# A change to a kernel

A Trainium2 kernel in raw Bass. Each change is traced through the code before it is run; then its result is given, and at the end why.

## The inputs

From the reference program:

~~~python
kernel_name = 'mk_vit_tower_d1_tok_img1024_r4_d382f7'
~~~

The reference program's inputs, by name, type and shape:

~~~text
x: float32 [16, 3, 96, 96]
L0_tok_W: float32 [256, 768]
L0_tok_b: float32 [256]
L0_attn_ln1_w: float32 [256]
L0_attn_ln1_b: float32 [256]
L0_attn_ln2_w: float32 [256]
L0_attn_ln2_b: float32 [256]
L0_attn_att_tmk: float32 [1, 1, 256]
L0_attn_att_tmv: float32 [1, 1, 256]
L0_attn_att_tmr: float32 [1, 1, 256]
L0_attn_time_decay: float32 [256]
L0_attn_time_first: float32 [256]
L0_attn_Wk: float32 [256, 256]
L0_attn_Wv: float32 [256, 256]
L0_attn_Wr: float32 [256, 256]
L0_attn_Wo: float32 [256, 256]
L0_attn_ffn_tmk: float32 [1, 1, 256]
L0_attn_ffn_tmr: float32 [1, 1, 256]
L0_attn_Wkey: float32 [1024, 256]
L0_attn_Wrec: float32 [256, 256]
L0_attn_Wval: float32 [256, 1024]
L0_ffn_w_gate: float32 [768, 256]
L0_ffn_w_up: float32 [768, 256]
L0_ffn_w_down: float32 [256, 768]
~~~

## The kernel

This version passes the check below. Parts that the changes do not touch are left out, as marked.

~~~python
import concourse.bass as bass
from concourse import mybir
from contextlib import ExitStack
P = 128
D = 256
FB = D // P
IMGS, TOK = 16, 36
NT = IMGS * TOK
PATCH = 3 * 16 * 16
PK = PATCH // P
WARM = 7
WARM_WKV = 9
WARM3 = 3
WARM4, WARM5, WARM6 = 3, 12, 6
PIECES = 6
CH = 2
CI = IMGS // CH
CT = NT // CH
TP = TOK + 1
HK = 1024 // P
FF = 768
FK = FF // P
EMB = 3
POOLED = (4, 5)
UP_EARLY = 2
QB = 32
ACT_SQ = (8, 7)
NQB = FF * D // P // QB
LN_EPS = 1e-5
NEG = -1e38
GAIN_TOP = 1e18
RND = 1.5 * 2.0 ** 23
WTOP = 1024.0
QMAX = 32767.0
TINY = 1e-12
VECS = ["L0_tok_b", "L0_attn_ln1_w", "L0_attn_ln1_b", "L0_attn_ln2_w", "L0_attn_ln2_b", "L0_attn_att_tmk",
        "L0_attn_att_tmv", "L0_attn_att_tmr", "L0_attn_time_decay", "L0_attn_time_first", "L0_attn_ffn_tmk",
        "L0_attn_ffn_tmr"]
def build(nc, patches_d, vecs_d, wtok_d, wk_d, wv_d, wr_d, wo_d, wrec_d, wkey_d, wval_d, wgate_d, wup_d,
# ... lines 40 to 42 left out
    ALU = mybir.AluOpType
    ACT = mybir.ActivationFunctionType
    AX = mybir.AxisListType
    ctx = ExitStack()
    with ctx:
        def sb(name, *shape, dtype=fp32):
            return ctx.enter_context(nc.sbuf_tensor(name, list(shape), dtype))
        def sem(name):
            return ctx.enter_context(nc.semaphore(name))
# ... lines 52 to 65 left out
        tok_b, ln1_w, ln1_b, ln2_w, ln2_b, tmk, tmv, tmr, decay, first, ftmk, ftmr = (
            vecs[:, i, :] for i in range(len(VECS)))
# ... lines 68 to 90 left out
        hn = sb("hn", P, CH, FB * CI, TP)
        dm, xk, xv, xr, tmp = (sb(n, P, CH, FB, CT) for n in ("dm", "xk", "xv", "xr", "tmp"))
        PT = FB * IMGS * TP
        arena = sb("arena", P, 12 * PT)
        def padded(i, n=1):
            return arena[:, i * PT:(i + n) * PT].rearrange("p (c i t) -> p c i t", c=CH, t=TP)
# ... lines 97 to 99 left out
        ex = [ex01[:, :, j * FB * CI:(j + 1) * FB * CI, :] for j in range(2)]
        gain = padded(4)
        ev = padded(6)
        aa, bb = padded(7), padded(8)
        def plain(i):
            return arena[:, i * PT:i * PT + FB * NT].rearrange("p (c b t) -> p c b t", c=CH, t=CT)
# ... lines 106 to 109 left out
        def big(i):
            return arena[:, i * FK * NT:(i + 1) * FK * NT].rearrange("p (k t) -> p k t", t=NT)
        gate, up, sig = big(0), big(1), big(2)
        def half(t, n, dtype):
            w = FK * NT // 2
            return t[:, n * w:(n + 1) * w].bitcast(dtype).rearrange("p (k t) -> p k t", t=NT)
# ... lines 116 to 118 left out
        def rows(t):
            return t[:, :, :, :].rearrange("p c b t -> p c (b t)")
# ... lines 121 to 135 left out
        ps = ctx.enter_context(nc.psum_tensor("ps", [P, 8, 512], fp32))
# ... lines 137 to 141 left out
        wneg_ready, wseg_ready, floor_ready = sem("wneg_ready"), sem("wseg_ready"), sem("floor_ready")
# ... lines 143 to 152 left out
        (tok_done, mean_done, var_done, k_done, v_done, r_done, o_done, rec_done, key_done, val_done) = (
            sem(n) for n in ("tok_done", "mean_done", "var_done", "k_done", "v_done", "r_done", "o_done",
                             "rec_done", "key_done", "val_done"))
        gate_done, up_done, down_done = sem("gate_done"), sem("up_done"), sem("down_done")
        h_ready, dev_ready, sq_ready, ln_ready, rstd_ready = (
            sem(n) for n in ("h_ready", "dev_ready", "sq_ready", "ln_ready", "rstd_ready"))
        h_dve_ready, dev_half_ready, sq_half_ready, fold_ready = (
            sem(n) for n in ("h_dve_ready", "dev_half_ready", "sq_half_ready", "fold_ready"))
        norm_ready, x0_ready, hn_ready, dm_ready, mix_ready = (
            sem(n) for n in ("norm_ready", "x0_ready", "hn_ready", "dm_ready", "mix_ready"))
        kp_ready, v_ready, abs_ready, ea_ready, soft_ready, logsig_ready, sig_r_ready = (
            sem(n) for n in ("kp_ready", "v_ready", "abs_ready", "ea_ready", "soft_ready", "logsig_ready",
                             "sig_r_ready"))
        pp_ready, first_ready, arg0_ready, arg1_ready, diff_ready, exp01_ready, gain_ready = (
            sem(n) for n in ("pp_ready", "first_ready", "arg0_ready", "arg1_ready", "diff_ready", "exp01_ready",
                             "gain_ready"))
        bonus_vec_ready, hn_pool_ready = sem("bonus_vec_ready"), sem("hn_pool_ready")
        ev_ready, weight_ready, value_ready, den_ready, bonus_ready, num_ready = (
            sem(n) for n in ("ev_ready", "weight_ready", "value_ready", "den_ready", "bonus_ready", "num_ready"))
        rneg_ready, joint_ready, lnden_ready, rw_ready = (
            sem(n) for n in ("rneg_ready", "joint_ready", "lnden_ready", "rw_ready"))
        hx_ready, relu_ready, hid_ready, hid_dve_ready = (
            sem(n) for n in ("hx_ready", "relu_ready", "hid_ready", "hid_dve_ready"))
        gated_ready, h2_ready = sem("gated_ready"), sem("h2_ready")
        mx_ready, mx1_ready, mxb_done, isc_ready, fac_ready, sc_ready, least_ready, part_ready = (
            sem(n) for n in ("mx_ready", "mx1_ready", "mxb_done", "isc_ready", "fac_ready", "sc_ready",
                             "least_ready", "part_ready"))
        up_f_ready, silu_f_ready, prod_pool_ready = (
            sem(n) for n in ("up_f_ready", "silu_f_ready", "prod_pool_ready"))
        mxup_ready, mxsilu_ready = sem("mxup_ready"), sem("mxsilu_ready")
        xq_ready, xq_act_ready, xhi_ready, xlo_ready = (
            sem(n) for n in ("xq_ready", "xq_act_ready", "xhi_ready", "xlo_ready"))
# ... lines 185 to 192 left out
        def cols(t, c):
            return t[:, c, :, :]
        def imgs(t, c, b=None):
            if b is None:
                return t[:, c, :, :].rearrange("p b (i t) -> p (b i) t", t=TOK)
            return t[:, c, b, :].rearrange("p (i t) -> p i t", t=TOK)
        def now(t, c, b=None):
            return t[:, c, :, 1:TP] if b is None else t[:, c, b * CI:(b + 1) * CI, 1:TP]
        def before(t, c, b=None):
            return t[:, c, :, 0:TOK] if b is None else t[:, c, b * CI:(b + 1) * CI, 0:TOK]
        def run(t, c):
            return t[:, c, :, :].rearrange("p i t -> p (i t)")
        def bank(n, count=1):
            return ps[:, n, 0:CT] if count == 1 else ps[:, n:n + count, 0:CT]
        def twice(ap):
            return ap.unsqueeze(1).to_broadcast([P, FB, CT])
        TOKB, VAR1 = (0, 2), (6, 7)
        TOKMB, HMEANB = 5, (0, 1)
        KB, VB, RB = (0, 6), (2, 0), (4, 2)
        WTB = (0, 1, 4, 5, 0, 1, 0, 5, 4)
        OB, VAR2, RECB, KEYB, VALB = (4, 0), (3, 1), (4, 0), (2, 3), (6, 4)
        MEAN3, VAR3 = (6, 2), (7, 3)
        OMB = (7, 3)
        VAR = (VAR1, VAR2, VAR3)
        HALVED = ((0, 0), (1, 0), (2, 1))
        TILEB = (2, 3, 4, 5, 0, 1)
        MXB = 6
# ... lines 220 to 241 left out
            sp.wait_ge(dma["stored"], 16 * CH * FB)
        @block.gpsimd
        def _(pool):
            pool.memset(ident[:, :], 0.0).then_inc(zeroed, 1)
            pool.memset(mean_w[:, :], 1.0 / D).then_inc(const_ready, 1)
            pool.memset(eps1[:, :], LN_EPS).then_inc(const_ready, 1)
            pool.memset(eps2[:, :], LN_EPS * LN_EPS).then_inc(const_ready, 1)
            pool.wait_ge(zeroed, 1)
            pool.affine_select(out=ident[:, :], in_=ident[:, :], compare_op=ALU.not_equal, fill=1.0, base=0,
                               pattern=[[-1, P]], channel_multiplier=1).then_inc(ident_ready, 1)
            pool.memset(hn[:, :, :, 0:1], 0.0).then_inc(const_ready, 1)
            for j in range(2):
                pool.memset(ex[j][:, :, :, 0:1], 0.0).then_inc(const_ready, 1)
            pool.memset(ev[:, :, :, 0:1], 0.0).then_inc(const_ready, 1)
            pool.memset(wseg[:, :, :, 0:1], NEG).then_inc(const_ready, 1)
            def first_column(c):
                pool.wait_ge(kp_ready, c + 1)
                pool.tensor_tensor(kp[:, c, :, 0:1].rearrange("p (b i) t -> p b (i t)", b=FB),
                                   kp[:, c, :, 1:2].rearrange("p (b i) t -> p b (i t)", b=FB),
                                   floor[:, :].unsqueeze(2).to_broadcast([P, FB, CI]), ALU.add).then_inc(first_ready, 1)
            def arrival_exponents(c):
                pool.wait_ge(diff_ready, FB * (c + 1))
                pool.tensor_scalar(now(ex[1], c), now(gain, c), -1.0, 0.0, ALU.mult, ALU.max).then_inc(arg1_ready, 1)
            def affine_second():
                pool.wait_ge(norm_ready, CH)
                for b in range(FB):
                    pool.tensor_scalar(now(hn, 1, b), imgs(tmp, 1, b), ln1_w[:, b:b + 1], ln1_b[:, b:b + 1], ALU.mult,
                                       ALU.add).then_inc(hn_pool_ready, 1)
            pool.wait_ge(floor_ready, 1)
            first_column(0)
            arrival_exponents(0)
            affine_second()
            first_column(1)
            arrival_exponents(1)
            def to_int(dst, src, i, m, ready):
                pool.wait_ge(fac_ready, i + 1)
                pool.tensor_scalar(dst[:, m, :], src[:, m, :], fac[:, i:i + 1], 0.0, ALU.mult, ALU.add)\
                    .then_inc(ready, 1)
            steps = [0]
            def small(ins):
                steps[0] += 1
                ins.then_inc(part_ready, 1)
                pool.wait_ge(part_ready, steps[0])
            def col(i):
                return part[:, i:i + 1]
            pool.wait_ge(fac_ready, 1)
            pool.tensor_scalar(least[:, 0:1], fac[:, 0:1], TINY, 0.0, ALU.mult, ALU.add).then_inc(least_ready, 1)
            for m in range(FK + 1):
                if 1 <= m < FK:
                    to_int(gate_q, gate, 1, m, gq_ready)
                if m:
                    pool.wait_ge(sig_ready, m)
                    pool.tensor_scalar(sig_q[:, m - 1, :], sig[:, m - 1, :], 65536.0, 0.0, ALU.mult, ALU.add)\
                        .then_inc(sigq_ready, 1)
            small(pool.tensor_tensor(col(0), fac[:, 1:2], fac[:, 0:1], ALU.mult))
            pool.tensor_scalar(least[:, 1:2], col(0), TINY * 65536.0, 0.0, ALU.mult, ALU.add).then_inc(least_ready, 1)
            for m in (1, 2, 3):
                to_int(up_q, up, 2, m, uq_pool_ready)
# ... lines 300 to 302 left out
            small(pool.tensor_tensor(col(1), col(1), fac[:, 3:4], ALU.mult))
            pool.tensor_scalar(least[:, 2:3], col(1), TINY * 65536.0, 0.0, ALU.mult, ALU.add).then_inc(least_ready, 1)
            for j, m in enumerate(POOLED):
                pool.wait_ge(silu_f_ready, j + 1)
# ... lines 307 to 318 left out
        def _(act):
# ... lines 320 to 331 left out
            def embed(c, b):
                act.wait_ge(tok_done, FB * c + b + 1)
                act.activation(h[:, c, b, :], bank(TOKB[c] + b), ACT.Identity, bias=tok_c[:, b:b + 1],
                               scale=1.0 / D).then_inc(h_ready, 1)
            def square(n, c):
                if (n, c) == (0, 0):
                    for b in range(FB):
                        act.wait_ge(tok_done, b + 1)
                        act.activation(sq[:, 0, b, :], bank(TOKB[0] + b), ACT.Square, bias=tok_c[:, b:b + 1],
                                       scale=1.0 / D).then_inc((sq_half_ready, sq_ready)[b], 1)
                elif n == 0:
                    act.wait_ge(h_ready, FB)
                    act.activation(cols(sq, c), cols(h, c), ACT.Square).then_inc(sq_ready, 1)
                elif (n, c) in HALVED:
                    act.wait_ge(dev_half_ready, HALVED.index((n, c)))
                    act.activation(sq[:, c, 0, :], dev[:, c, 0, :], ACT.Square).then_inc(sq_half_ready, 1)
                    act.wait_ge(dev_ready, CH * (n - 1) + c + 1)
                    act.activation(sq[:, c, 1, :], dev[:, c, 1, :], ACT.Square).then_inc(sq_ready, 1)
                else:
                    act.wait_ge(dev_ready, CH * (n - 1) + c + 1)
                    act.activation(cols(sq, c), cols(dev, c), ACT.Square).then_inc(sq_ready, 1)
            def rstd(n, c):
                act.wait_ge(var_done, CH * n + c + 1)
                t = lnr[:, c, 0, :]
                act.activation(t, bank(VAR[n][c]), ACT.Ln, bias=eps1[:, :]).then_inc(ln_ready, 1)
                if n == 0:
                    act.activation(lnr[:, c, 1, :], bank(VAR[n][c]), ACT.Ln, bias=eps2[:, :],
                                   scale=1.0 + LN_EPS).then_inc(ln_ready, 1)
                    t = lnr[:, c, :, :]
                    act.wait_ge(ln_ready, 2 * (c + 1))
                else:
                    act.wait_ge(ln_ready, 2 * CH + CH * (n - 1) + c + 1)
                act.activation(t, t, ACT.Exp, scale=-0.5).then_inc(rstd_ready, 1)
            def affine(n, c):
                act.wait_ge(norm_ready, CH * n + c + 1)
                if n == 1:
                    act.wait_ge(mix_ready, 3 * FB * (c + 1))
                w, o = ((ln1_w, ln1_b), (ln2_w, ln2_b))[n]
                for b in range(FB):
                    act.activation(now(hn, c, b), imgs(tmp if n == 0 else xv, c, b), ACT.Identity,
                                   bias=o[:, b:b + 1], scale=w[:, b:b + 1]).then_inc(hn_ready, 1)
            def key_out(c):
                act.wait_ge(k_done, c + 1)
                act.activation(kp[:, c, :, 1:TP].rearrange("p (b i) t -> p b i t", b=FB),
                               bank(KB[c], 2).rearrange("p b (i t) -> p b i t", t=TOK), ACT.Copy).then_inc(kp_ready, 1)
            def value_out(c):
                act.wait_ge(v_done, c + 1)
                act.activation(cols(v, c), bank(VB[c], 2), ACT.Copy).then_inc(v_ready, 1)
            def centre_out(ks):
                act.wait_ge(wo_shift_ready, 1)
                for k in ks:
                    act.activation(wo_mean[:, k, :], mean_w[:, :], ACT.Copy, scale=wo_sum[:, k:k + 1])\
                        .then_inc(wo_mean_ready, 1)
                    act.activation(wo[:, k, :], wo[:, k, :], ACT.Identity, bias=wo_shift[:, k:k + 1])\
                        .then_inc(wo_ready, 1)
            def hmean_out(c):
                act.wait_ge(hmean_done, c + 1)
                act.activation(hmean[:, c, :], bank(HMEANB[c]), ACT.Identity, bias=tok_mean[:, 0:1])\
                    .then_inc(hmean_ready, 1)
            def out_mean(c):
                act.wait_ge(omean_done, c + 1)
                act.activation(lnr[:, c, 1, :], bank(OMB[c]), ACT.Copy).then_inc(omean_ready, 1)
            def soft_abs(n, c):
                if n == 0:
                    act.wait_ge(r_done, FB * (c + 1))
                else:
                    act.wait_ge(rec_done, c + 1)
                    act.wait_ge(logsig_ready, c + 1)
                    act.wait_ge(rw_ready, c + 1)
                act.activation(cols(ea, c), bank((RB, RECB)[n][c], 2), ACT.Abs).then_inc(abs_ready, 1)
            def soft_neg(c):
                act.wait_ge(r_done, FB * (c + 1))
                act.activation(cols(xr, c), bank(RB[c], 2), ACT.Relu, scale=-1.0).then_inc(rneg_ready, 1)
            def soft_exp(n, c):
                act.wait_ge(abs_ready, CH * n + c + 1)
                act.activation(cols(ea, c), cols(ea, c), ACT.Exp, scale=-1.0).then_inc(ea_ready, 1)
            def soft_log(c):
                act.wait_ge(ea_ready, CH + c + 1)
                act.activation(cols(ea, c), cols(ea, c), ACT.Ln, bias=1.0).then_inc(soft_ready, 1)
            def sigmoid_out(n, c):
                act.wait_ge(logsig_ready, CH * n + c + 1)
                act.activation(cols(ea, c), cols(ea, c), ACT.Exp).then_inc(sig_r_ready, 1)
            def exps01(c):
                act.wait_ge(diff_ready, FB * (c + 1))
                act.activation(now(ex[0], c), now(gain, c), ACT.Relu).then_inc(arg0_ready, 1)
                act.wait_ge(arg0_ready, c + 1)
                act.wait_ge(arg1_ready, c + 1)
                act.activation(now(ex01, c), now(ex01, c), ACT.Exp, scale=-1.0).then_inc(exp01_ready, 1)
            def gain_out(c):
                if c == 0:
                    act.wait_ge(bonus_vec_ready, 1)
                for b in range(FB):
                    act.activation(now(gain, c, b), now(gain, c, b), ACT.Exp, bias=bonus[:, b:b + 1])\
                        .then_inc(gain_ready, 1)
            def joint_log(c):
                act.wait_ge(joint_ready, c + 1)
                act.activation(cols(den, c), cols(den, c), ACT.Ln).then_inc(lnden_ready, 1)
            def weights_out(g0, g1):
                flat = ffn_hi[:, :, :].rearrange("p a b -> p (a b)")
                for g in range(g0, g1):
                    act.wait_ge(wt_done, g + 1)
                    act.activation(flat[:, g * 512:(g + 1) * 512], ps[:, WTB[g], :], ACT.Copy)\
                        .then_inc(wt_hi_ready, 1)
            def relu(c, m):
                act.wait_ge(key_done, HK * c + m + 1)
                if c == 0 and m == 0:
                    act.wait_ge(tok_done, FB * CH)
                act.activation(hidden[:, m, c * CT:(c + 1) * CT], bank(KEYB[m % 2]), ACT.Relu)\
                    .then_inc(relu_ready, 1)
            def square_hidden(c, m):
                act.wait_ge(relu_ready, HK * c + m + 1)
                t = hidden[:, m, c * CT:(c + 1) * CT]
                act.activation(t, t, ACT.Square).then_inc(hid_ready, 1)
            square(0, 0)
            rstd(0, 0)
            affine(0, 0)
            embed(1, 0)
            embed(1, 1)
            square(0, 1)
            key_out(0)
            rstd(0, 1)
            centre_out((0,))
            exps01(0)
            gain_out(0)
            value_out(0)
            soft_abs(0, 0)
            soft_exp(0, 0)
            centre_out((1,))
            joint_log(0)
            soft_neg(0)
            sigmoid_out(0, 0)
            hmean_out(0)
            hmean_out(1)
            square(1, 0)
            rstd(1, 0)
            key_out(1)
            affine(1, 0)
            exps01(1)
            soft_abs(0, 1)
            value_out(1)
            gain_out(1)
            soft_neg(1)
            soft_abs(1, 0)
            soft_exp(0, 1)
            relu(0, 0)
            relu(0, 1)
            joint_log(1)
            relu(0, 2)
            relu(0, 3)
            relu(0, 4)
            sigmoid_out(0, 1)
            relu(0, 5)
            soft_exp(1, 0)
            relu(0, 6)
            square_hidden(0, 0)
            square_hidden(0, 1)
            relu(0, 7)
            square_hidden(0, 2)
            square_hidden(0, 3)
            soft_log(0)
            square(1, 1)
            square_hidden(0, 4)
            square_hidden(0, 5)
            square_hidden(0, 6)
            square_hidden(0, 7)
            rstd(1, 1)
            sigmoid_out(1, 0)
            affine(1, 1)
            relu(1, 0)
            square_hidden(1, 0)
            relu(1, 1)
            soft_abs(1, 1)
            square_hidden(1, 1)
            relu(1, 2)
# ... lines 506 to 525 left out
            def sigmoid_table():
                act.preload_act_table_set("sigmoid_and_others")
            sigmoid_table()
            out_mean(0)
            act.wait_ge(fac_ready, 1)
            act.activation(cols(x_q, 1), cols(dev, 1), ACT.Copy, scale=fac[:, 0:1]).then_inc(xq_act_ready, 1)
            out_mean(1)
            def evacuate(dst, i, done, ready, m):
                for c in range(CH):
                    act.wait_ge(done, CH * m + c + 1)
                    act.activation(dst[:, m, c * CT:(c + 1) * CT], bank(TILEB[(CH * m + c) % 6]), ACT.Copy,
                                   scale=wrow[:, i, m:m + 1]).then_inc(ready, 1)
            def to_int(dst, src, i, m, ready):
                act.activation(dst[:, m, :], src[:, m, :], ACT.Copy, scale=fac[:, i:i + 1]).then_inc(ready, 1)
            act.wait_ge(wrow_ready, 3 * 2)
            for m in range(FK):
# ... lines 542 to 544 left out
            act.wait_ge(isc_ready, 2)
            act.activation(sc[:, 1:2], isc[:, 1:2], ACT.Copy, scale=isc[:, 0:1]).then_inc(sc_ready, 1)
            act.wait_ge(sc_ready, 1)
            for m in range(FK):
# ... lines 549 to 573 left out
        def _(dve):
            def block_maxima(i):
                dve.wait_ge(dma["in_ffn%d" % i], 16)
                w3 = ffn_raw[:, i, :].rearrange("p (n q) -> p n q", q=QB)
                dve.tensor_reduce(bmax[:, i, :], w3, AX.X, ALU.max, apply_absolute_value=True)\
                    .then_inc(bmax_ready, 1)
            def block_scales(i):
                dve.wait_ge(bmax_ready, i + 1)
                dve.tensor_scalar(bmax[:, i, :], bmax[:, i, :], 1.0 / 7.0, TINY, ALU.mult, ALU.max)\
                    .then_inc(bscale_ready, 1)
                dve.wait_ge(bscale_ready, i + 1)
                dve.reciprocal(binv[:, i, :], bmax[:, i, :]).then_inc(binv_ready, 1)
            def round_weights(i):
                w3 = ffn_raw[:, i, :].rearrange("p (n q) -> p n q", q=QB)
                q3 = ffn_int[:, :].rearrange("p (n q) -> p n q", q=QB)
                if i:
                    dve.wait_ge(wq_ready, i)
                dve.wait_ge(binv_ready, i + 1)
                dve.tensor_tensor(q3, w3, binv[:, i, :].unsqueeze(2).to_broadcast([P, NQB, QB]),
                                  ALU.mult).then_inc(wround_ready, 1)
            def row_scales(i):
                blocks = FK if i < 2 else FB
                s3 = bmax[:, i, :].rearrange("p (m n) -> p m n", m=blocks)
                dve.wait_ge(bscale_ready, i + 1)
                dve.tensor_reduce(wrow[:, i, 0:blocks], s3, AX.X, ALU.max).then_inc(wrow_ready, 1)
                dve.wait_ge(wrow_ready, 2 * i + 1)
                dve.reciprocal(wrinv[:, i, 0:blocks], wrow[:, i, 0:blocks]).then_inc(wrinv_ready, 1)
# ... lines 601 to 606 left out
            def rescale(i):
                w3 = ffn_raw[:, i, :].rearrange("p (n q) -> p n q", q=QB)
                q3 = ffn_int[:, :].rearrange("p (n q) -> p n q", q=QB)
                dve.wait_ge(wround_ready, i + 1)
                dve.wait_ge(brel_ready, i + 1)
                dve.tensor_tensor(w3, q3, bmax[:, i, :].unsqueeze(2).to_broadcast([P, NQB, QB]),
                                  ALU.mult).then_inc(wq_ready, 1)
            def weights_low(g0, g1):
                flat, low = (t[:, :, :].rearrange("p a b -> p (a b)") for t in (ffn_hi, ffn_lo))
                for g in range(g0, g1):
                    s = slice(g * 512, (g + 1) * 512)
                    dve.wait_ge(wt_hi_ready, g + 1)
                    dve.tensor_tensor(low[:, s], ps[:, WTB[g], :], flat[:, s], ALU.subtract)\
                        .then_inc(wt_lo_ready, 1)
            def local_max(c):
                dve.wait_ge(norm_ready, 2 * CH + c + 1)
                dve.tensor_reduce(mx[:, 0, c:c + 1], cols(dev, c), AX.XY, ALU.max, apply_absolute_value=True)\
                    .then_inc(mx_ready, 1)
            def embed(c, b):
                dve.wait_ge(dma["in_vecs"], 16)
                dve.wait_ge(tok_done, FB * c + b + 1)
                dve.tensor_scalar(h[:, c, b, :], bank(TOKB[c] + b), 1.0 / D, tok_c[:, b:b + 1], ALU.mult,
                                  ALU.add).then_inc(h_dve_ready, 1)
            def centre_weights(j):
                dve.wait_ge(dma["in_wtok%d" % j], 16)
                dve.tensor_reduce(wtok_sum[:, j:j + 1], wtok[:, j, :], AX.X, ALU.add).then_inc(wtok_sum_ready, 1)
                dve.wait_ge(wtok_sum_ready, j + 1)
                dve.tensor_scalar(wtok[:, j, :], wtok[:, j, :], float(D), wtok_sum[:, j:j + 1], ALU.mult, ALU.subtract)\
                    .then_inc(wtok_ready, 1)
            def centre_bias():
                dve.wait_ge(tok_mean_done, 1)
                dve.tensor_copy(tok_mean[:, :], ps[:, TOKMB, 0:1]).then_inc(tok_mean_ready, 1)
                dve.wait_ge(tok_mean_ready, 1)
                dve.tensor_scalar(tok_c[:, :], tok_b, tok_mean[:, 0:1], None, ALU.subtract).then_inc(tok_c_ready, 1)
            def deviation(c):
                dve.wait_ge(mean_done, c + 1)
                if (2, c) in HALVED:
                    dve.tensor_tensor(dev[:, c, 0, :], h[:, c, 0, :], bank(MEAN3[c]), ALU.subtract)\
                        .then_inc(dev_half_ready, 1)
                    dve.tensor_tensor(dev[:, c, 1, :], h[:, c, 1, :], bank(MEAN3[c]), ALU.subtract)\
                        .then_inc(dev_ready, 1)
                else:
                    dve.tensor_tensor(cols(dev, c), cols(h, c), twice(bank(MEAN3[c])), ALU.subtract)\
                        .then_inc(dev_ready, 1)
            def fold_tokens(c):
                dve.wait_ge(h2_ready, FB * (c + 1))
                dve.tensor_tensor(dev[:, c, 0, :], h[:, c, 0, :], h[:, c, 1, :], ALU.add).then_inc(fold_ready, 1)
            def fold_squares(n, c):
                dve.wait_ge(sq_ready, CH * n + c + 1)
                dve.tensor_tensor(sq[:, c, 0, :], sq[:, c, 0, :], sq[:, c, 1, :], ALU.add).then_inc(fold_ready, 1)
            def normalise(n, c):
                dve.wait_ge(rstd_ready, CH * n + c + 1)
                if (n, c) == (0, 0):
                    dve.wait_ge(h_dve_ready, FB)
                dst, centred = ((tmp, h), (xv, dev), (dev, dev))[n]
                dve.tensor_tensor(cols(dst, c), cols(centred, c), twice(lnr[:, c, 1 if n == 0 else 0, :]), ALU.mult)\
                    .then_inc(norm_ready, 1)
            def outer_norm(c):
                dve.wait_ge(rstd_ready, c + 1)
                dve.tensor_tensor(cols(x0, c), cols(h, c), twice(lnr[:, c, 0, :]), ALU.mult)\
                    .then_inc(x0_ready, 1)
            def shift(n, c):
                if (n, c) == (0, 1):
                    dve.wait_ge(hn_pool_ready, FB)
                else:
                    dve.wait_ge(hn_ready, FB * (1, 2, 3)[CH * n + c - (n > 0)])
                dve.tensor_tensor(imgs(dm, c), now(hn, c), before(hn, c), ALU.subtract).then_inc(dm_ready, 1)
            def mix(n, c, j):
                dve.wait_ge(dm_ready, CH * n + c + 1)
                dst, m = (((xk, tmk), (xv, tmv), (xr, tmr)) if n == 0 else ((xr, ftmr), (xk, ftmk)))[j]
                for b in range(FB):
                    dve.scalar_tensor_tensor(imgs(dst, c, b), imgs(dm, c, b), m[:, b:b + 1],
                                             before(hn, c, b), ALU.mult, ALU.add).then_inc(mix_ready, 1)
            def maxima(c):
                dve.wait_ge(kp_ready, c + 1)
                dve.wait_ge(first_ready, c + 1)
                dve.tensor_tensor_scan(run(pp, c), wseg[:, :, :, :].rearrange("p b i t -> p (b i t)"), run(kp, c), NEG,
                                       ALU.add, ALU.max).then_inc(pp_ready, 1)
            def exponents(c):
                dve.wait_ge(pp_ready, c + 1)
                for b in range(FB):
                    dve.scalar_tensor_tensor(now(gain, c, b), now(kp, c, b), wneg[:, b:b + 1],
                                             before(pp, c, b), ALU.subtract, ALU.subtract).then_inc(diff_ready, 1)
            def arrival(c):
                dve.wait_ge(exp01_ready, c + 1)
                dve.wait_ge(v_ready, c + 1)
                dve.tensor_tensor(now(ev, c), now(ex[1], c), imgs(v, c), ALU.mult).then_inc(ev_ready, 1)
            def weight_state(c):
                dve.wait_ge(exp01_ready, c + 1)
                dve.tensor_tensor_scan(run(bb, c), run(ex[0], c), run(ex[1], c), 0.0, ALU.mult, ALU.add)\
                    .then_inc(weight_ready, 1)
            def value_state(c):
                dve.wait_ge(ev_ready, c + 1)
                dve.tensor_tensor_scan(run(aa, c), run(ex[0], c), run(ev, c), 0.0, ALU.mult, ALU.add)\
                    .then_inc(value_ready, 1)
            def denominator(c):
                dve.wait_ge(gain_ready, FB * (c + 1))
                dve.wait_ge(weight_ready, c + 1)
                dve.scalar_tensor_tensor(imgs(den, c), now(gain, c), GAIN_TOP, before(bb, c), ALU.min, ALU.add)\
                    .then_inc(den_ready, 1)
            def numerator(c):
                dve.wait_ge(gain_ready, FB * (c + 1))
                dve.wait_ge(v_ready, c + 1)
                dve.scalar_tensor_tensor(imgs(num, c), now(gain, c), GAIN_TOP, imgs(v, c), ALU.min, ALU.mult)\
                    .then_inc(bonus_ready, 1)
                dve.wait_ge(bonus_ready, c + 1)
                dve.wait_ge(value_ready, c + 1)
                dve.tensor_tensor(imgs(num, c), imgs(num, c), before(aa, c), ALU.add).then_inc(num_ready, 1)
            def joint(c):
                dve.wait_ge(den_ready, c + 1)
                dve.wait_ge(ea_ready, c + 1)
                dve.scalar_tensor_tensor(cols(den, c), cols(ea, c), 1.0, cols(den, c), ALU.add, ALU.mult)\
                    .then_inc(joint_ready, 1)
            def logsig(n, c):
                if n == 0:
                    dve.wait_ge(rneg_ready, c + 1)
                    dve.wait_ge(lnden_ready, c + 1)
                    dve.scalar_tensor_tensor(cols(ea, c), cols(xr, c), -1.0, cols(den, c), ALU.mult,
                                             ALU.subtract).then_inc(logsig_ready, 1)
                else:
                    dve.wait_ge(soft_ready, c + 1)
                    dve.scalar_tensor_tensor(cols(ea, c), bank(RECB[c], 2), 0.0, cols(ea, c), ALU.min,
                                             ALU.subtract).then_inc(logsig_ready, 1)
            def rwkv(c):
                dve.wait_ge(num_ready, c + 1)
                dve.wait_ge(sig_r_ready, c + 1)
                dve.tensor_tensor(cols(tmp, c), cols(num, c), cols(ea, c), ALU.mult).then_inc(rw_ready, 1)
            def residual(c):
                dve.wait_ge(x0_ready, c + 1)
                for b in range(FB):
                    dve.wait_ge(o_done, FB * c + b + 1)
                    last = dve.tensor_tensor(dev[:, c, b, :], x0[:, c, b, :], bank(OB[c] + b), ALU.add)
                    if b == 0 and (1, c) in HALVED:
                        last.then_inc(dev_half_ready, 1)
                last.then_inc(dev_ready, 1)
            def square_relu(c, m):
                dve.wait_ge(relu_ready, HK * c + m + 1)
                t = hidden[:, m, c * CT:(c + 1) * CT]
                dve.tensor_tensor(t, t, t, ALU.mult).then_inc(hid_dve_ready, 1)
            def hx(c):
                dve.wait_ge(dev_ready, c + 1)
                dve.tensor_tensor(cols(h, c), cols(h, c), cols(dev, c), ALU.add).then_inc(hx_ready, 1)
            def out_centre():
                dve.wait_ge(dma["in_wo"], 16)
                dve.tensor_reduce(wo_sum[:, :], wo[:, :, :], AX.X, ALU.add).then_inc(wo_sum_ready, 1)
                dve.wait_ge(wo_sum_ready, 1)
                dve.tensor_scalar(wo_shift[:, :], wo_sum[:, :], -1.0 / D, None, ALU.mult).then_inc(wo_shift_ready, 1)
            def add_mean(c):
                dve.wait_ge(h2_ready, FB * (c + 1))
                dve.wait_ge(omean_ready, c + 1)
                dve.tensor_tensor(cols(h, c), cols(h, c), twice(lnr[:, c, 1, :]), ALU.add).then_inc(h3_ready, 1)
            def channel_out(c, b):
                dve.wait_ge(sig_r_ready, CH + c + 1)
                dve.wait_ge(hx_ready, c + 1)
                dve.wait_ge(val_done, FB * c + b + 1)
                dve.tensor_tensor(xv[:, c, b, :], ea[:, c, b, :], bank(VALB[c] + b), ALU.mult).then_inc(gated_ready, 1)
                dve.wait_ge(gated_ready, FB * c + b + 1)
                dve.tensor_tensor(h[:, c, b, :], h[:, c, b, :], xv[:, c, b, :], ALU.add).then_inc(h2_ready, 1)
            for j in range(PK):
                centre_weights(j)
            centre_bias()
            dve.wait_ge(tok_c_ready, 1)
            dve.wait_ge(sq_half_ready, 1)
            embed(0, 0)
            dve.wait_ge(sq_ready, 1)
            embed(0, 1)
            dve.wait_ge(const_ready, 8)
            dve.tensor_scalar(floor[:, :], first, 0.0, None, ALU.min).then_inc(floor_ready, 1)
            dve.wait_ge(floor_ready, 1)
            dve.wait_ge(wneg_ready, 1)
            dve.tensor_scalar(wneg[:, :], wneg[:, :], -1.0, None, ALU.mult).then_inc(wneg_ready, 1)
            dve.wait_ge(wneg_ready, 2)
            dve.tensor_tensor(bonus[:, :], first, wneg[:, :], ALU.add).then_inc(bonus_vec_ready, 1)
            dve.memset(wseg[:, :, :, 1:TP], 0.0).then_inc(wseg_ready, 1)
            dve.wait_ge(wseg_ready, 1)
            for b in range(FB):
                dve.tensor_scalar(wseg[:, b, :, 1:TP], wseg[:, b, :, 1:TP], wneg[:, b:b + 1], None, ALU.add)\
                    .then_inc(wseg_ready, 1)
            dve.wait_ge(wseg_ready, 1 + FB)
            normalise(0, 0)
            outer_norm(0)
            shift(0, 0)
            mix(0, 0, 0)
            mix(0, 0, 1)
            mix(0, 0, 2)
            out_centre()
            maxima(0)
            exponents(0)
            block_maxima(0)
            weight_state(0)
            denominator(0)
            arrival(0)
            joint(0)
            value_state(0)
            normalise(0, 1)
            logsig(0, 0)
            numerator(0)
            rwkv(0)
            shift(0, 1)
            mix(0, 1, 0)
            mix(0, 1, 1)
            residual(0)
            mix(0, 1, 2)
            outer_norm(1)
            normalise(1, 0)
            maxima(1)
            shift(1, 0)
            mix(1, 0, 0)
            exponents(1)
            mix(1, 0, 1)
# ... lines 817 to 862 left out
            def reduce_max(i, count, ready, seen):
                dve.wait_ge(ready, seen)
                dve.tensor_reduce(mx1[:, i:i + 1], mx[:, i, 0:count], AX.X, ALU.max).then_inc(mx1_ready, 1)
            def scale(i, floor_col):
                dve.wait_ge(mxb_done, i + 1)
                if floor_col is not None:
                    dve.wait_ge(least_ready, floor_col + 1)
                dve.tensor_scalar(spill[:, :], ps[:, MXB, 0:P], 1.0 / QMAX,
                                  TINY if floor_col is None else least[:, floor_col:floor_col + 1], ALU.mult, ALU.max,
                                  accum_out=isc[:, i:i + 1]).then_inc(isc_ready, 1)
                dve.wait_ge(isc_ready, i + 1)
                dve.reciprocal(fac[:, i:i + 1], isc[:, i:i + 1]).then_inc(fac_ready, 1)
# ... lines 875 to 890 left out
            def up_max(m):
                dve.wait_ge(up_ready, CH * (m + 1))
                dve.tensor_reduce(mx[:, 2, m:m + 1], up[:, m, :], AX.X, ALU.max, apply_absolute_value=True)\
                    .then_inc(mxup_ready, 1)
# ... lines 895 to 921 left out
            def product_max(m):
                if m in POOLED:
                    dve.wait_ge(prod_pool_ready, m - POOLED[0] + 1)
                else:
                    dve.wait_ge(prod_ready, m + 1)
                dve.tensor_reduce(mx[:, 4, m:m + 1], up[:, m, :], AX.X, ALU.max,
                                  apply_absolute_value=True).then_inc(mx_ready, 1)
            def up_product(m):
                dve.tensor_tensor(up[:, m, :], silu_q[:, m, :], up_q[:, m, :], ALU.mult).then_inc(prod_ready, 1)
# ... lines 931 to 963 left out
            for c in range(CH):
                for m in range(FB):
                    dve.wait_ge(down_done, FB * c + m + 1)
                    dve.scalar_tensor_tensor(x0[:, c, m, :], bank(FB * c + m), out_sc[:, m:m + 1], h[:, c, m, :],
                                             ALU.mult, ALU.add).then_inc(out_ready, 1)
        @block.tensor
        def _(pe):
            def product(dst, w, src, m, c, blocks):
                for k in range(blocks):
                    last = pe.matmul(dst, w[:, k, m * P:(m + 1) * P], src[:, c, k, :], start=(k == 0), stop=(k == blocks - 1))
                return last
            def bias_mean():
                pe.wait_ge(dma["in_vecs"], 16)
                for b in range(FB):
                    last = pe.matmul(ps[:, TOKMB, 0:1], mean_w[:, :], tok_b[:, b:b + 1], start=(b == 0),
                                     stop=(b == FB - 1))
                last.then_inc(tok_mean_done, 1)
            def embed_mean(c):
                if c == 0:
                    pe.wait_ge(wtok_mean_ready, PK)
                    pe.wait_ge(kp_ready, 1)
                for k in range(PK):
                    last = pe.matmul(bank(HMEANB[c]), wtok_mean[:, k, :], patches[:, c, k, :], start=(k == 0),
                                     stop=(k == PK - 1))
                last.then_inc(hmean_done, 1)
            def embed_first():
                for k in range(PK):
                    if k == 5:
                        bias_mean()
                    pe.wait_ge(wtok_ready, k + 1)
                    pe.wait_ge(dma["in_patch0_%d" % k], 16)
                    for m in range(FB):
                        last = pe.matmul(bank(TOKB[0] + m), wtok[:, k, m * P:(m + 1) * P], patches[:, 0, k, :],
                                         start=(k == 0), stop=(k == PK - 1))
                        if k == PK - 1:
                            last.then_inc(tok_done, 1)
            def embed(c, m, k0, k1):
                if (c, m, k0) == (1, 0, 0):
                    pe.wait_ge(dma["in_patch1"], 16)
                for k in range(k0, k1):
                    last = pe.matmul(bank(TOKB[c] + m), wtok[:, k, m * P:(m + 1) * P], patches[:, c, k, :],
                                     start=(k == 0), stop=(k == PK - 1))
                if k1 == PK:
                    last.then_inc(tok_done, 1)
            def spread(dst, src, c):
                for k in range(FB):
                    last = pe.matmul(dst, mean_w[:, :], src[:, c, k, :], start=(k == 0),
                                     stop=(k == FB - 1))
                return last
            def project(w, src, banks, done, c):
                for m in range(FB):
                    last = product(bank(banks[c] + m), w, src, m, c, FB)
                last.then_inc(done, 1)
            def key_head(c, ms=range(FB)):
                if c == 0:
                    pe.wait_ge(dma["in_wk"], 16)
                    pe.wait_ge(sq_ready, 1)
                    pe.wait_ge(h_dve_ready, FB)
                else:
                    pe.wait_ge(ln_ready, 2 * CH)
                pe.wait_ge(mix_ready, 3 * FB * c + FB)
                for m in ms:
                    last = product(bank(KB[c] + m), wk, xk, m, c, FB)
                if m == FB - 1:
                    last.then_inc(k_done, 1)
            def value_head(c):
                if c == 0:
                    pe.wait_ge(dma["in_wv"], 16)
                    pe.wait_ge(h_ready, FB)
                else:
                    pe.wait_ge(hmean_ready, CH)
                pe.wait_ge(mix_ready, 3 * FB * c + 2 * FB)
                project(wv, xv, VB, v_done, c)
            def receptance_head(c, m):
                if c == 0:
                    pe.wait_ge(dma["in_wr"], 16)
                    pe.wait_ge(tok_mean_ready, 1)
                else:
                    pe.wait_ge(v_ready, 1)
                    pe.wait_ge(ln_ready, 2 * CH + 1)
                pe.wait_ge(mix_ready, 3 * FB * (c + 1))
                product(bank(RB[c] + m), wr, xr, m, c, FB).then_inc(r_done, 1)
# ... lines 1046 to 1060 left out
            def wkv_out(c):
                if c == 0:
                    pe.wait_ge(wo_ready, FB)
                    pe.wait_ge(rneg_ready, 1)
                else:
                    pe.wait_ge(v_ready, CH)
                pe.wait_ge(rw_ready, c + 1)
                for m in range(FB):
                    product(bank(OB[c] + m), wo, tmp, m, c, FB).then_inc(o_done, 1)
            def warm(count, b):
                for _ in range(count):
                    pe.matmul(ps[:, b, 0:P], mean_w[:, :], mean_w[:, :], start=True, stop=True)
            def warm_wkv():
                pe.wait_ge(den_ready, 1)
                warm(WARM_WKV, 6)
            def half_mean(dst, src, c, b):
                return pe.matmul(dst, mean_w[:, :], src[:, c, b, :], start=(b == 0),
                                 stop=(b == FB - 1))
            def half_var(n, c):
                pe.wait_ge(sq_half_ready, HALVED.index((n, c)) + 1)
                half_mean(bank(VAR[n][c]), sq, c, 0)
                pe.wait_ge(sq_ready, CH * n + c + 1)
                half_mean(bank(VAR[n][c]), sq, c, 1).then_inc(var_done, 1)
            def var1():
                pe.wait_ge(sq_ready, 2)
                spread(bank(VAR1[1]), sq, 1).then_inc(var_done, 1)
            pe.wait_ge(const_ready, 1)
            def spread_fold(dst, src, c, count):
                pe.wait_ge(fold_ready, count)
                return pe.matmul(dst, mean_w[:, :], src[:, c, 0, :], start=True, stop=True)
            def out_means(c):
                if c == 0:
                    pe.wait_ge(wo_mean_ready, FB)
                for k in range(FB):
                    pe.matmul(bank(OMB[c]), wo_mean[:, k, :], tmp[:, c, k, :], start=(k == 0), stop=False)
                if c == 0:
                    spread_maxima(0)
                pe.matmul(bank(OMB[c]), ident[:, :], hmean[:, c, :], start=False, stop=True).then_inc(omean_done, 1)
            def var2():
                spread_fold(bank(VAR2[1]), sq, 1, 1).then_inc(var_done, 1)
            def mean3_fold():
                spread_fold(bank(MEAN3[0]), dev, 0, 2).then_inc(mean_done, 1)
            def var3_fold():
                spread_fold(bank(VAR3[0]), sq, 0, 3).then_inc(var_done, 1)
            def receptance(c):
                if c == 0:
                    pe.wait_ge(dma["in_wrec"], 16)
                else:
                    pe.wait_ge(ln_ready, 3 * CH)
                pe.wait_ge(mix_ready, 3 * FB * CH + 2 * FB * c + FB)
                project(wrec, xr, RECB, rec_done, c)
            def keys(c, m0, m1):
                if (c, m0) == (0, 0):
                    pe.wait_ge(dma["in_wkey"], 16)
                    pe.wait_ge(rneg_ready, CH)
                pe.wait_ge(mix_ready, 3 * FB * CH + 2 * FB * (c + 1))
                for m in range(m0, m1):
                    n = HK * c + m
                    if n >= 2:
                        pe.wait_ge(relu_ready, n - 1)
                    product(bank(KEYB[m % 2]), wkey, xk, m, c, FB).then_inc(key_done, 1)
            def values(c, m, k0=0, k1=HK):
                if c == 0:
                    pe.wait_ge(dma["in_wval"], 16)
                    pe.wait_ge(ln_ready, 2 * CH + 1)
                else:
                    pe.wait_ge(logsig_ready, CH + 1)
                for k in range(k0, k1):
                    if m == 0 and k < ACT_SQ[c]:
                        pe.wait_ge(hid_ready, sum(ACT_SQ[:c]) + k + 1)
                    elif m == 0:
# ... lines 1132 to 1136 left out
            def mean3(b):
                pe.wait_ge(h2_ready, FB + b + 1)
                if b == 0:
                    pe.wait_ge(relu_ready, HK * CH)
                last = half_mean(bank(MEAN3[1]), h, 1, b)
                if b == FB - 1:
                    last.then_inc(mean_done, 1)
# ... lines 1144 to 1184 left out
            def spread_maxima(i):
                pe.wait_ge(mx1_ready, i + 1)
                if i == 0:
                    pe.wait_ge(dev_ready, 2 * CH)
                    pe.wait_ge(ident_ready, 1)
                else:
                    pe.wait_ge(isc_ready, i)
                pe.transpose(ps[:, MXB, 0:P], mx1[:, i:i + 1].to_broadcast([P, P]), ident[:, :])\
                    .then_inc(mxb_done, 1)
            def tokens(t):
                return lambda k, c: t[:, c, k, :]
            def products(t):
                return lambda k, c: t[:, k, c * CT:(c + 1) * CT]
            def split_product(dst, w, hi, lo, ks, m, c, start, stop, lo_ready=None, count=0):
                ws = slice(m * P, (m + 1) * P)
                for k in ks:
                    pe.matmul(dst, w[0][:, k, ws], hi(k, c), start=start and k == ks[0], stop=False)
                    pe.matmul(dst, w[1][:, k, ws], hi(k, c), start=False, stop=False)
                if lo_ready is not None:
                    pe.wait_ge(lo_ready, count)
                for k in ks:
                    last = pe.matmul(dst, w[0][:, k, ws], lo(k, c), start=False, stop=stop and k == ks[-1])
                return last
# ... lines 1208 to 1243 left out
            def down(c, m, k):
                pe.wait_ge(ohi_ready, k + 1)
                pe.wait_ge(wt_lo_ready, 7 + 3 * k // FK)
                last = split_product(bank(FB * c + m), wdown, products(prod_hi), products(prod_lo), (k,), m, c, k == 0, k == FK - 1,
                                     olo_ready, k + 1)
                if k == FK - 1:
                    last.then_inc(down_done, 1)
# ... lines 1251 to 1259 left out
def kernel(**inputs):
# ... lines 1261 to 1263 left out
    def inner(w):
        return w.reshape(-1, P, w.shape[1]).transpose(1, 0, 2)
    def outer(w):
        return w.reshape(-1, P, w.shape[1]).transpose(1, 0, 2).reshape(P, -1)
# ... lines 1268 to 1281 left out
    for name, a in arrays.items():
        feeds[name + "_dram"] = np.ascontiguousarray(a)
        args.append(nc.dram_tensor(name + "_dram", a.shape, mybir.dt.float32, kind="ExternalInput").ap())
    out = nc.dram_tensor("out_dram", (P, FB, NT), mybir.dt.float32, kind="ExternalOutput").ap()
# ... lines 1286 to 1290 left out
~~~

## The check

Each version is built for the chip and then run in the instruction-level simulator with its race detector on. The run must end, and the outputs must be finite and agree with the reference within bounds. A version can fail by a data race, a semaphore race, a deadlock, NaN or inf, wrong values, a read of memory that it has not written, or a refusal by the build. The simulator fills memory that was never written with NaN and refuses most reads of bytes that still belong to an earlier tile.

## Change 1, to the kernel above

~~~diff
--- before.py
+++ after.py
@@ -166,7 +166,7 @@
         pp_ready, first_ready, arg0_ready, arg1_ready, diff_ready, exp01_ready, gain_ready = (
             sem(n) for n in ("pp_ready", "first_ready", "arg0_ready", "arg1_ready", "diff_ready", "exp01_ready",
                              "gain_ready"))
-        bonus_vec_ready, hn_pool_ready = sem("bonus_vec_ready"), sem("hn_pool_ready")
+        bonus_vec_ready = sem("bonus_vec_ready")
         ev_ready, weight_ready, value_ready, den_ready, bonus_ready, num_ready = (
             sem(n) for n in ("ev_ready", "weight_ready", "value_ready", "den_ready", "bonus_ready", "num_ready"))
         rneg_ready, joint_ready, lnden_ready, rw_ready = (
@@ -254,25 +254,12 @@
                 pool.memset(ex[j][:, :, :, 0:1], 0.0).then_inc(const_ready, 1)
             pool.memset(ev[:, :, :, 0:1], 0.0).then_inc(const_ready, 1)
             pool.memset(wseg[:, :, :, 0:1], NEG).then_inc(const_ready, 1)
-            def first_column(c):
+            pool.wait_ge(floor_ready, 1)
+            for c in range(CH):
                 pool.wait_ge(kp_ready, c + 1)
                 pool.tensor_tensor(kp[:, c, :, 0:1].rearrange("p (b i) t -> p b (i t)", b=FB),
                                    kp[:, c, :, 1:2].rearrange("p (b i) t -> p b (i t)", b=FB),
                                    floor[:, :].unsqueeze(2).to_broadcast([P, FB, CI]), ALU.add).then_inc(first_ready, 1)
-            def arrival_exponents(c):
-                pool.wait_ge(diff_ready, FB * (c + 1))
-                pool.tensor_scalar(now(ex[1], c), now(gain, c), -1.0, 0.0, ALU.mult, ALU.max).then_inc(arg1_ready, 1)
-            def affine_second():
-                pool.wait_ge(norm_ready, CH)
-                for b in range(FB):
-                    pool.tensor_scalar(now(hn, 1, b), imgs(tmp, 1, b), ln1_w[:, b:b + 1], ln1_b[:, b:b + 1], ALU.mult,
-                                       ALU.add).then_inc(hn_pool_ready, 1)
-            pool.wait_ge(floor_ready, 1)
-            first_column(0)
-            arrival_exponents(0)
-            affine_second()
-            first_column(1)
-            arrival_exponents(1)
             def to_int(dst, src, i, m, ready):
                 pool.wait_ge(fac_ready, i + 1)
                 pool.tensor_scalar(dst[:, m, :], src[:, m, :], fac[:, i:i + 1], 0.0, ALU.mult, ALU.add)\
@@ -414,6 +401,7 @@
             def exps01(c):
                 act.wait_ge(diff_ready, FB * (c + 1))
                 act.activation(now(ex[0], c), now(gain, c), ACT.Relu).then_inc(arg0_ready, 1)
+                act.activation(now(ex[1], c), now(gain, c), ACT.Relu, scale=-1.0).then_inc(arg1_ready, 1)
                 act.wait_ge(arg0_ready, c + 1)
                 act.wait_ge(arg1_ready, c + 1)
                 act.activation(now(ex01, c), now(ex01, c), ACT.Exp, scale=-1.0).then_inc(exp01_ready, 1)
@@ -456,33 +444,34 @@
             value_out(0)
             soft_abs(0, 0)
             soft_exp(0, 0)
+            soft_neg(0)
+            joint_log(0)
+            affine(0, 1)
+            sigmoid_out(0, 0)
             centre_out((1,))
-            joint_log(0)
-            soft_neg(0)
-            sigmoid_out(0, 0)
             hmean_out(0)
             hmean_out(1)
             square(1, 0)
             rstd(1, 0)
             key_out(1)
             affine(1, 0)
+            value_out(1)
+            soft_neg(1)
+            soft_abs(0, 1)
             exps01(1)
-            soft_abs(0, 1)
-            value_out(1)
+            relu(0, 0)
             gain_out(1)
-            soft_neg(1)
-            soft_abs(1, 0)
+            relu(0, 1)
             soft_exp(0, 1)
-            relu(0, 0)
-            relu(0, 1)
-            joint_log(1)
             relu(0, 2)
             relu(0, 3)
+            joint_log(1)
             relu(0, 4)
             sigmoid_out(0, 1)
             relu(0, 5)
+            soft_abs(1, 0)
+            relu(0, 6)
             soft_exp(1, 0)
-            relu(0, 6)
             square_hidden(0, 0)
             square_hidden(0, 1)
             relu(0, 7)
@@ -666,10 +655,7 @@
                 dve.tensor_tensor(cols(x0, c), cols(h, c), twice(lnr[:, c, 0, :]), ALU.mult)\
                     .then_inc(x0_ready, 1)
             def shift(n, c):
-                if (n, c) == (0, 1):
-                    dve.wait_ge(hn_pool_ready, FB)
-                else:
-                    dve.wait_ge(hn_ready, FB * (1, 2, 3)[CH * n + c - (n > 0)])
+                dve.wait_ge(hn_ready, FB * (CH * n + c + 1))
                 dve.tensor_tensor(imgs(dm, c), now(hn, c), before(hn, c), ALU.subtract).then_inc(dm_ready, 1)
             def mix(n, c, j):
                 dve.wait_ge(dm_ready, CH * n + c + 1)
@@ -777,28 +763,28 @@
             dve.tensor_scalar(wneg[:, :], wneg[:, :], -1.0, None, ALU.mult).then_inc(wneg_ready, 1)
             dve.wait_ge(wneg_ready, 2)
             dve.tensor_tensor(bonus[:, :], first, wneg[:, :], ALU.add).then_inc(bonus_vec_ready, 1)
+            normalise(0, 0)
             dve.memset(wseg[:, :, :, 1:TP], 0.0).then_inc(wseg_ready, 1)
             dve.wait_ge(wseg_ready, 1)
             for b in range(FB):
                 dve.tensor_scalar(wseg[:, b, :, 1:TP], wseg[:, b, :, 1:TP], wneg[:, b:b + 1], None, ALU.add)\
                     .then_inc(wseg_ready, 1)
             dve.wait_ge(wseg_ready, 1 + FB)
-            normalise(0, 0)
-            outer_norm(0)
             shift(0, 0)
             mix(0, 0, 0)
             mix(0, 0, 1)
             mix(0, 0, 2)
             out_centre()
+            outer_norm(0)
             maxima(0)
             exponents(0)
+            normalise(0, 1)
             block_maxima(0)
             weight_state(0)
             denominator(0)
             arrival(0)
             joint(0)
             value_state(0)
-            normalise(0, 1)
             logsig(0, 0)
             numerator(0)
             rwkv(0)
@@ -1113,6 +1099,7 @@
                 if (c, m0) == (0, 0):
                     pe.wait_ge(dma["in_wkey"], 16)
                     pe.wait_ge(rneg_ready, CH)
+                    pe.wait_ge(abs_ready, CH)
                 pe.wait_ge(mix_ready, 3 * FB * CH + 2 * FB * (c + 1))
                 for m in range(m0, m1):
                     n = HK * c + m
~~~

### Trace

1. The diff, hunk by hunk.
 - Semaphores: `hn_pool_ready` is dropped, `bonus_vec_ready` stays.
 - GpSimd: `arrival_exponents` and `affine_second` go. The `kp` column 0 writes remain as a loop over c = 0, 1.
 - `exps01`: ScalarE now writes `ex[1]` too and increments `arg1_ready`.
 - ScalarE order: `affine(0, 1)` is added. `centre_out((1,))`, `soft_neg`, `soft_abs`, `value_out(1)`, `exps01(1)`, `gain_out(1)`, `joint_log`, and relus move.
 - `shift`: the wait becomes `hn_ready >= FB*(CH*n+c+1)`.
 - VectorE order: `normalise(0, 0)`, `outer_norm(0)` and `normalise(0, 1)` move.
 - TensorE `keys(0,0)`: a wait `abs_ready >= 2` is added.

2. Removed name. In printed code `hn_pool_ready` was incremented in `affine_second` and waited in `shift`. Both uses are gone. No other printed use remains.

3. GpSimd. The waits that go are `diff_ready` 2 and 4, and `norm_ready` 2. The remaining sequence is floor_ready 1, kp_ready 1, write `kp[0]` column 0, kp_ready 2, write `kp[1]` column 0. `key_out` writes columns 1:TP with the kp_ready increment, so the read of column 1 is ordered. `maxima(c)` waits `first_ready >= c+1`. The next GpSimd work waits `fac_ready >= 1`, which VectorE gives much later. Did that work need the removed waits? The removed ones concern `gain` and `tmp` reads that no longer happen on this engine. Nothing printed after them uses those orders.

4. `exps01` arithmetic. GpSimd computed max(-x, 0). ScalarE computes `Relu(scale * x)` with scale -1.0, the same value. Then Exp with scale -1 runs in place over `now(ex01, c)`. It waits `arg0_ready >= c+1` and `arg1_ready >= c+1`, each incremented once per chunk in the order 0, 1. Reading and rewriting `ex01` is thus behind both completions. Column 0 of `ex[1]` is a GpSimd memset and disjoint from 1:TP; VectorE's `const_ready >= 8` covers it (mean_w, eps1, eps2, hn, two ex, ev, wseg make 8).

5. Can `gain_out(c)` overwrite `gain` while `ex[1]` is being formed? `gain_out(c)` follows the in-order waits on arg0 and arg1, which are increments of the two readers. Closed for both chunks.

6. `affine(0, 1)` on ScalarE. It waits `norm_ready >= 2`, reads `tmp[:,1]` and writes `hn[:,1]` columns 1:TP. The norm_ready order is (0,0)=1, (0,1)=2, (1,0)=3, unchanged by the moves. hn_ready runs 2, 4, 6, 8 over affine (0,0), (0,1), (1,0), (1,1), which is also the ScalarE order. `shift` waits 2, 4, 6, 8. The old table (1,2,3) times 2 skipped the GpSimd one, so the new count agrees. `rwkv(1)` rewrites `tmp[:,1]` only after VectorE's `shift(0,1)` saw hn_ready 4, so the read of `tmp` is finished. `affine(1,1)` still waits mix_ready 12 before rewriting `hn[1]`.

7. VectorE moves. `normalise(0,0)` needs rstd_ready 1 and h_dve_ready 2; both `embed(0, b)` stand above it. `wseg` is still complete before `maxima(0)`. `outer_norm(0)` now runs after `out_centre`. It reads `lnr[:,0,0,:]`, which `rstd(1,0)` overwrites. That rstd needs var_done 3, then `square(1,0)`, then `residual(0)`, which waits x0_ready 1. Ordered. `h[:,0]` is changed later by VectorE in `hx(0)`, which waits dev_ready 1, also after `residual(0)`.

8. Does `normalise(0,1)` before `weight_state(0)` form a cycle? It needs rstd_ready 2. On ScalarE `rstd(0,1)` stands before `exps01(0)`, whose result `weight_state(0)` needs anyway. `exponents(0)` has already issued. `key_out(0)`, ahead of that rstd, needs mix_ready 2, also earlier on VectorE. No cycle. `h[:,1]` is ready through h_ready, square, var_done and rstd.

9. ScalarE, first chunk. New order: soft_exp(0,0), soft_neg(0), joint_log(0), affine(0,1), sigmoid_out(0,0), centre_out(1). `joint(0)` needs ea_ready 1, gain_ready 2 and v_ready 1 (through arrival), all earlier on ScalarE. `logsig(0,0)` needs rneg 1 and lnden 1. `rwkv(0)` needs sig_r 1. VectorE then meets `shift(0,1)` with hn_ready 4 available. `wkv_out(0)` waits wo_ready 2, given by the moved centre_out, which needs only wo_shift_ready. It also waits rneg 1 for banks 4, 5, which follows soft_abs(0,0).

10. ScalarE, second chunk. `value_out(1)` comes before `exps01(1)`. It needs v_done 2: `value_head(1)` waits hmean_ready 2 and mix_ready 10, from `mix(0,1,1)`. `soft_neg(1)` and `soft_abs(0,1)` need r_done 4, which needs ln_ready 5 (rstd(1,0)) and mix_ready 12. All are ahead. Does `v[1]` or `ea[1]` overlay live padded data? The four `plain` definitions are left out; the printed buffers leave four other slots of 12 plausible, but this is not certain from the print.

11. Banks 2, 3. `RB[1]` is 2, 3 and `KEYB` is (2, 3). With soft_neg(1) now before soft_abs(0,1), rneg_ready 2 no longer covers the Abs read of these banks. The added `pe.wait_ge(abs_ready, CH)` does: abs_ready is 1 for (0,0), 2 for (0,1), 3 for (1,0). `key_done` needs both, so no matmul meets the Abs read in one bank.

12. `relu(0,0)` now precedes `gain_out(1)`. keys(0,0) need rneg 2, abs 2 and mix_ready 16. mix 16 is reached at `mix(1,0,1)`, whose VectorE predecessors include `maxima(1)` (kp_ready 2, first_ready 2), `shift(1,0)` (hn_ready 6) and `exponents(1)`. None needs `gain_out(1)` or `exps01(1)`. Keys n=2, 3 wait relu_ready 1, 2, so relu(0,2) and relu(0,3) proceed before joint_log(1). `sigmoid_out(0,1)` was already after relu(0,4), so `wkv_out(1)` already sat after keys 0 to 4 in TensorE order. The call order of TensorE is left out. A hidden wait on den_ready 2 before the keys would deadlock, but the printed `warm_wkv` waits only den_ready 1.

13. `soft_abs(1,0)` after relu(0,5). It waits rec_done 1, logsig_ready 1, rw_ready 1, all available. `soft_exp(1,0)` waits abs_ready 3, and ea_ready stays 1, 2, 3 for (0,0), (0,1), (1,0), so `joint(1)` at 2 and `soft_log(0)` at 3 see the right producers. Banks 4, 5 are next written by `values(1)` after logsig_ready 3, which depends on this Abs through soft_log(0).

14. Weighing. Counts, bank hand-offs and the two orders of waits close in the printed lines. The riskiest new access is the Abs read of banks 2, 3 after soft_neg(1), closed by `pe.wait_ge(abs_ready, CH)`. The remaining risk lies in left-out TensorE order and buffer slots. The forecast is that the version passes.

Verdict before the run: it passes the check (chance of passing: 90 in 100).

### Result

The version passed the check. It also gave the right result on a Trainium2 chip.

## Why change 1 passed

A near version failed with a data race:

~~~text
PsumBankConflict: PSUM bank conflict (core 0): PE WRITE(ps) and the earlier Activation READ(ps) both use PSUM bank 2, partitions 0-31, and nothing orders them: the earlier instruction is Activation instruction #57 and engine PE is only synchronized with Activation instructions through #56.
Prior Instruction I-265 : ACT Activation wait:S[r_done]>=4 out=[dt.float32@arena_set+13600:[[14208, 128], [1, 576]]] in=[dt.float32@ps_set+1024:[[4096, 128], [512, 2], [1, 288]], 0, 1, 0] func=ActivationFunctionType.Abs  update:S[abs_ready]++1
[cut]
~~~

From that version to this one:

~~~diff
--- before.py
+++ after.py
@@ -1100,4 +1100,5 @@
                     pe.wait_ge(dma["in_wkey"], 16)
                     pe.wait_ge(rneg_ready, CH)
+                    pe.wait_ge(abs_ready, CH)
                 pe.wait_ge(mix_ready, 3 * FB * CH + 2 * FB * (c + 1))
                 for m in range(m0, m1):
~~~

The weakest place is the handover of PSUM banks 2 and 3. `RB[1]` is 2, so `soft_neg(1)` and `soft_abs(0, 1)` both read banks 2 and 3, and `KEYB = (2, 3)` writes them next.

The change puts `soft_neg(1)` first, so `pe.wait_ge(rneg_ready, CH)` no longer implies that the Abs has finished. The added `pe.wait_ge(abs_ready, CH)` does: `abs_ready` reaches 1 at (0, 0) and 2 at (0, 1), and (1, 0) gives only the third increment.

The near version lacks that one line. Its message names an Abs that waits `r_done>=4`, reads both banks at `ps_set+1024` and updates `abs_ready`, which is `soft_abs(0, 1)`. TensorE is ordered only through ScalarE #56, likely `soft_neg(1)`. The writer is not named beyond PE; likely it is the first matmul of `keys(0, 0)` into bank 2. In the kernel before the change, `soft_abs(0, 1)` stood before `soft_neg(1)`, so `rneg_ready` 2 covered both reads.

The deciding rule is in the Trainium skill's PSUM page and in the message: two engines must be kept apart per bank and quadrant. The page says that the hardware does not arbitrate and that colliding reads mostly return wrong data. The near version on a chip: not run.

The trace in hindsight. Step 11 decided it: it named the swapped readers and the line that covers the Abs. Recounted and right: 8 `const_ready` increments, `hn_ready` 2, 4, 6, 8, `mix_ready` 10 and 16, `logsig_ready` 3.

Step 10's "four other slots of 12 plausible" was a guess over left-out lines. The message now places `ea` chunk 1 at 13600 = 11 * 1184 + 576, slot 11, apart from the printed slots 4, 6, 7 and 8; the slot of `v` stays unprinted. Step 12's doubt about "a hidden wait on den_ready 2" before the keys is settled by the pass.

To carry over. When two reads of one PSUM bank on one engine swap places, check that the next writer's wait covers the read that now comes last, and count that semaphore's increments in issue order.
